# A change to a kernel

A Trainium2 kernel in Tile. Each change is traced through the code before it is run; then its result is given, and at the end why.

## The inputs

From the reference program:

~~~python
kernel_name = 'mk_gnn_resnorm_d1_gnn_r16_4ca5b6'
~~~

The reference program's inputs, by name, type and shape:

~~~text
x: float32 [3125, 768]
src: int32 [53125]
dst: int32 [53125]
edge_type_3: int32 [53125]
L0_gnn_W1: float32 [3, 768, 768]
L0_gnn_q1: float32 [768, 4]
L0_gnn_k1: float32 [768, 4]
L0_gnn_b1: float32 [768]
L0_gnn_W2: float32 [3, 768, 768]
L0_gnn_q2: float32 [768, 1]
L0_gnn_k2: float32 [768, 1]
L0_gnn_b2: float32 [768]
~~~

## The kernel

This version passes the check below. Parts that the changes do not touch are left out, as marked.

~~~python
from bisect import bisect_right
from contextlib import ExitStack
import concourse.bass as bass
import concourse.tile as tile
from concourse import mybir
from concourse._compat import with_exitstack
from concourse.masks import make_identity
F32 = mybir.dt.float32
F32R = mybir.dt.float32r
F16 = mybir.dt.float16
BF = mybir.dt.bfloat16
I32 = mybir.dt.int32
AF = mybir.ActivationFunctionType
ALU = mybir.AluOpType
AX = mybir.AxisListType
ENG = mybir.EngineType
PSUM = bass.MemoryType.PSUM
DRAM = bass.MemoryType.DRAM
P = 128
NEG_SLOPE = 0.2
EPS = 1e-16
LN_EPS = 1e-5
BIG = float(2**100)
NOWHERE = 1 << 13
REACH = 64
GRP = 8
class Counted:
    def __init__(self, engine):
        self.engine, self.cycles, self.done = engine, 0, []
    def add(self, i, to, moving):
        n = 1
        for k in to.shape[1:]:
            n *= k
        if moving.dtype == F32:
            n *= 4
            if to.shape[0] <= 32:
                n //= 4
        self.cycles += max(n, 64)
        self.done.append((self.cycles, i.ins.name))
        return i
    def matmul(self, to, weights, moving, **more):
        return self.add(self.engine.matmul(to, weights, moving, **more), to, moving)
    def transpose(self, to, a, unit):
        return self.add(self.engine.transpose(to, a, unit), to, a)
    def before(self, cycles):
        i = bisect_right(self.done, (cycles, "~"))
        return self.done[i - 1][1] if i else None
def _index(ap):
    return bass.IndirectOffsetOnAxis(ap=ap, axis=0)
SL = 17
CAP = SL * P
SLF = 14
FRONT = 256
BACK = CAP + P + 256
WINDOW = ((0,), (0,), (0,), (0, 1), (0, 1), (1,), (1,), (1,), (1, 2), (1, 2), (2,), (2,), (2, 3), (2, 3), (3,), (3,),
          (3,))
NARROW = ((0,), (0, 1), (0, 1), (1, 2), (1, 2), (2,), (2, 3), (3,), (3, 4), (3, 4), (4, 5), (4, 5), (5, 6), (5, 6),
          (6, 7), (6, 7), (7,))
WHOLE = 2
CUT = 8
STEPS2 = {"first": (8.4, 9, 9.05, 11.3, 11.35, 17.4),
          "second": (16.35, 17.5, 17.55, 19.8, 19.85, 25.9),
          "f": (-4, 5),
          "marks": 3,
          "h": (26.1, 26.45, 28.4, 28.5, 34.52, 34.6, 34.62),
          "d": ((37, 38.5, 16), (43.2, 45.2, 20), (45.5, 47, 16), (51.7, 53.7, 20)),
          "second0": (13.3, 13.35, 13.4, 13.5, 13.6, 13.65),
          "sums0": (13.45, 13.55),
          "busy": ((0.3, 40), (9.02, 12)),
          "copy": 0.1,
          "tail": 1,
          "move": 3.3,
          "warm": (9, 6),
          "w2": 17.05}
# ... lines 75 to 81 stand in the diff
          "d": ((19.5, 22.5, 7), (22.8, 26.2, 5)),
          "y": (26.6, 26.7, 26.8, 29.5, 29.6),
          "x": 30}
@with_exitstack
def kernel_body(
    ctx: ExitStack,
    tc: tile.TileContext,
    x: bass.AP,
    x_t: bass.AP,
    w1_t: bass.AP,
    src: bass.AP,
    dst: bass.AP,
    etype: bass.AP,
    layers,
    out: bass.AP,
):
    nc = tc.nc
    N, D = x.shape
    R = layers[0]["W"].shape[0]
    E = src.shape[0]
    NB = (N + P - 1) // P
    NP = NB * P
    DT = D // P
    HALF = D // 2
    l1, l2 = layers
    H1 = l1["H"]
    F1 = D // H1
    EP = 125
    ET = E // EP
    assert EP * ET == E and D % P == 0 and H1 == 4 and l2["H"] == 1 and R == 3
    RW = D + 4
    HW = RW // 2
    EARLY = 6
    GB = NB - 4
    NX = 14
    CW = F1 + 1
    LL = FRONT + E + BACK
    NK = (NB - 1) * SL + SLF
    V, S, G, T = nc.vector, nc.scalar, nc.gpsimd, Counted(nc.tensor)
    OOB = float(1 << 20)
    dram = ctx.enter_context(tc.tile_pool(name="fdram", bufs=1, space=DRAM))
    keep = ctx.enter_context(tc.tile_pool(name="keep", bufs=1))
    first_rows = {0: 0, 1: 1, 2: 2}
    ed_d = dram.tile([4, LL], F32, name="ed_d")
    dr_d = dram.tile([1, LL], BF, name="dr_d")
    tab1 = dram.tile([NP * R, RW], F32, name="ftab1")
    tab2 = dram.tile([NP * R, RW], F32, name="ftab2")
    xb_d = dram.tile([NP + P, D], F32, name="xb_d")
    q1_d = dram.tile([NP + P, H1 * R * 3], BF, name="q1_d")
    w2_d = dram.tile([R * DT * P, 2 * D], F32, name="w2_d")
    ident = keep.tile([P, P], F32, name="fident")
    make_identity(nc, ident)
    row = keep.tile([P, P], F32, name="frow")
    G.iota(row, pattern=[[1, P]], base=0, channel_multiplier=0, allow_small_or_imprecise_dtypes=True)
    col = keep.tile([P, 1], F32, name="fcol")
    G.iota(col, pattern=[[0, 1]], base=0, channel_multiplier=1, allow_small_or_imprecise_dtypes=True)
    rel3 = keep.tile([P, R, 3], F32, name="rel3")
    for r in range(R):
        V.memset(rel3[:, r, :], float(r))
    starts = keep.tile([1, 3, 32], I32, name="starts")
    V.memset(starts, 0)
    n_all = keep.tile([P, NB + 1], F32, name="n_all")
# ... lines 144 to 170 left out
    class Buffers:
        def __init__(self, more):
            w = [("W", i) for i in range(R * DT)]
            self.waiting = w[:DT] + [("x", b) for b in range(2)]
            for m in range(DT // 2, R * DT // 2):
                self.waiting += w[2 * m:2 * m + 2] + [("T", 2 * m), ("T", 2 * m + 1)]
# ... lines 177 to 214 left out
    def prepare(work, pools, wide, half):
# ... lines 216 to 234 left out
        V.tensor_scalar(dB, di, BIG, None, op0=ALU.mult)
# ... lines 236 to 246 left out
        V.scalar_tensor_tensor(rx, si, float(R), ti, op0=ALU.mult, op1=ALU.add)
# ... lines 248 to 270 left out
        V.tensor_tensor(junk, dB, win[:, REACH:ET + REACH], op=ALU.is_equal)
# ... lines 272 to 280 left out
        T.matmul(pc[:1, :2], ones, cnt, start=True, stop=True)
        V.tensor_copy(bad, pc[:1, :2])
        yield
    def times(to, a, parts):
        for f in range(DT // 2):
            for i, t in enumerate(parts):
                for c in range(2):
                    o = 32 * (2 * i + c)
                    T.matmul(to[o:o + 32, :P], a[:, DT // 2 * i + f, :], t[:, f, c * P:(c + 1) * P], start=(f == 0),
# ... lines 290 to 293 left out
    def weights_kq(buf, work, psum, kqr, kqs, split, piece, rows_out, more):
        V.memset(kqs, 0.0)
        V.tensor_copy(kqs[:, :, 0:8], kqr.rearrange("p t s h -> p t (s h)"))
        def warm(n):
            bank = psum.tile([P, 512], F32, name="bank", bufs=2)
            for _ in range(n):
                T.matmul(bank[:, :P], ident, ident, start=True, stop=True)
        parts = {}
        def turn(m):
            r, t = divmod(2 * m, DT)
            made = parts[m] = []
            if r == 0:
                for i in range(2):
                    pt = psum.tile([P, 2, 512], F32, name="pt", bufs=2)
                    for c in range(2):
                        for f in range(DT // 2):
                            T.transpose(pt[:, c, f * P:(f + 1) * P], buf["W", 2 * m + c][:, (3 * i + f) * P:(3 * i + f + 1) * P],
                                        ident)
                    made.append(pt)
            for i in range(2):
# ... lines 314 to 319 left out
                else:
                    made.append(buf["T", 2 * m + i].rearrange("p (f n) -> p f n", f=DT // 2))
            for c in (range(2) if m != 2 else (1, 0)):
                i = 2 * m + c
                hi, lo = (w[:, :, :F1] for w in heads(t + c, r))
                own = buf["W", i].rearrange("p (h f) -> p h f", h=H1)
                S.copy(hi, own)
                (V if i % 3 == 2 else G).tensor_sub(lo, own, hi.bitcast(F32))
                if i == 5:
                    split(0)
                buf.free("W", i)
        prod = {}
        def product(m):
            r, t = divmod(2 * m, DT)
            pk = psum.tile([P, 512], F32, name="bank", bufs=2)
            times(pk, kqs, parts.pop(m))
            if r > 0:
                for i in range(2):
                    buf.free("T", 2 * m + i)
            sm = work.tile([P, P], F32, name="sm", bufs=2)
            S.copy(sm, pk[:, :P])
            prod[m] = r, t, sm
        def place(r, t, sm):
            pb = psum.tile([P, 2, 512], F32, name="pt", bufs=2)
            T.transpose(pb[:, 0, :P], sm, ident)
            parts = pb[:, 0, :P].rearrange("p (g k) -> p g k", g=4)[:, :, :8]
            g = work.tile([P, 2, 8], F32, name="g16", bufs=2)
            V.tensor_copy(g, parts[:, 2:4])
            w = pb[:, 1, :16].rearrange("p (c k) -> p c k", c=2)
            V.tensor_add(w, g, parts[:, 0:2])
            k, o = divmod(r, WHOLE)
            for a, (hi, lo) in ((w[:, :, :H1], [m[:, t:t + 2, o * RW + F1:(o + 1) * RW:CW] for m in weights[k]]),
                                (w[:, :, H1:], [m[:, t:t + 2, RW + r:WB:R] for m in weights[1]])):
                V.tensor_copy(hi, a)
                V.tensor_sub(lo, a, hi.bitcast(F32))
        def placed(m):
            place(*prod.pop(m))
        warm(STEPS2["warm"][0])
        turn(0)
        turn(1)
        product(0)
        warm(STEPS2["warm"][1])
        turn(2)
        product(1)
        warm(STEPS2["warm"][1])
        placed(0)
        product(2)
        placed(1)
        placed(2)
        split(1)
        for r in range(1, R):
            m = 3 * r
            for j in range(4):
                piece()
                rows_out(1)
                if j < 3:
                    turn(m + j)
                    product(m + j)
                if j > 0:
                    placed(m + j - 1)
                if r == 1:
                    more(1)
    def base(b):
        return SLF + (b - 1) * SL if b else 0
    def slots(b):
        return SL if b else SLF
# ... lines 386 to 391 stand in the diff
        if b in first_rows:
            i = rfirst[:, first_rows[b]]
        return G.indirect_dma_start(out=to, out_offset=None, in_=tab, in_offset=_index(i[:, j:j + 1]),
                                    bounds_check=NP * R - 1, oob_is_err=False)
    reached = {}
    whole_dep = mybir.DependencyInfo(mybir.DependencyClass.Sync, mybir.DependencyReason.DATA)
    def paced(i, stage, b, j, ahead, waits=True):
        if j == 0:
            reached[stage, b] = T.cycles
        if waits and (stage, b - 1) in reached and b > 1:
            a, e = reached[stage, b - 1], reached[stage, b]
            name = T.before((e if ahead < 0 else a) + (j + ahead) * (e - a) / SL)
            tc.add_manual_dep(i.ins, name, whole_dep, reason="the gathers keep the pace of the products")
    def start(b, into):
        if b == 0:
            return 0
        if b not in into:
            into[b] = nc.sync.value_load(starts[0:1, 0, b:b + 1], min_val=0, max_val=E)
        return into[b]
    def nodes(b, t):
        if b == 0:
            return t[0:P]
        return t[bass.ds(nc.sync.value_load(starts[0:1, 1, b:b + 1], min_val=0, max_val=N), P)]
    def at(t, rw, off, ap, s):
        c = t[rw:rw + 1, bass.ds(s + (FRONT + off), 1)]
        return bass.AP(tensor=c.tensor, offset=c.offset, ap=ap)
    a_st = {}
    edge_rows = []
    c_st = {}
    xs = {}
    def c_load(work, b):
        r0 = start(b, regs)
        n = slots(b)
        nx = work.tile([P, 1], F32, name="nx", bufs=1)
        nc.sync.dma_start(nx, at(ed_d, 1, n * P, [[0, P], [1, 1]], r0))
        dw = work.tile([SL, P], F32, name="dw", bufs=1)
        nc.sync.dma_start(dw[:n], at(ed_d, 1, 0, [[P, n], [1, P]], r0))
        c_st[b] = nx, dw
    def a_load(pre, b):
        s = a_st[b] = {}
        r0 = start(b, regs)
        s["T"] = edge_rows[b % 2]
        nc.sync.dma_start(s["T"][:3 * SL], at(ed_d, 0, 0, [[LL, 3], [P, SL], [1, P]], r0))
    def s_load(b, parts):
        s = a_st[b]
        r0 = start(b, regs)
        s["sT"] = []
        a = 0
        for t in parts:
            n = min(t.shape[-1] // P, SL - a)
            nc.sync.dma_start(t[:, :n * P], at(dr_d, 0, a * P, [[0, P], [1, n * P]], r0))
            s["sT"] += [t[:, i * P:(i + 1) * P] for i in range(n)]
            a += n
        s["parts"] = [t[:, :t.shape[-1] // P * P] for t in parts]
    def q_at(b):
        a_st[b]["at"] = nodes(b, q1_d)
    def q_load(b, to):
        a_st[b]["q"] = to
        nc.sync.dma_start(to, a_st[b].pop("at"))
    def feature_rows(t):
        if t < H1:
            return [(0, t * F1, P)]
# ... lines 454 to 460 left out
        to, n = ((D, 4), (RW + D, 2))[c]
# ... lines 462 to 465 left out
    def d_products(groups, due):
        turns = 0
        for b, p in groups:
# ... lines 469 to 472 left out
            for t in range(DT):
                for s, w in ((0, 0), (0, 1), (1, 0)):
                    T.matmul(po[:, :n], xt[b][:, s, t, :], weights[k][w][:, t, f:f + n], start=(i == 0),
# ... lines 476 to 481 left out
        to = tab1[b * P * R:(b + 1) * P * R, :].rearrange("(p r) f -> p r f", r=R)
# ... lines 483 to 497 left out
    def phase1(pre, work, psum, left, due, more):
# ... lines 499 to 503 left out
        def a_index(b):
            s = st[b]
            t = s["pi"] = work.tile([P, 64], F32, name="pi", bufs=2)
            for i in range(2):
                for j in range(4):
                    V.transpose(t[32 * j:32 * j + 32, 32 * i:32 * i + 32],
                                s["T"][32 * i:32 * i + 32, 32 * j:32 * j + 32])
# ... lines 511 to 548 left out
            more = work.tile([1, 2], F32, name="more", bufs=1)
# ... lines 550 to 574 left out
        def a_q2(b):
# ... lines 576 to 579 left out
            for j in range(SL):
                T.matmul(pq[:, j // hs, (j % hs) * nq:(j % hs + 1) * nq], s["sT"][j],
# ... lines 582 to 642 left out
            ev.setdefault(n, []).append((f, a))
        TAIL = 6 * (GB - 1)
        S0 = 10
        when(8, pad_rows)
        for b in range(NB):
            c = S0 + 5 * b
            when(c - 3 if b else S0 - 1, c_load, work, b)
            when(c - 2 if b else S0 - 1, a_load, pre, b)
            when(c + 1, a_index, b)
            when(c + 2, a_index2, b)
            when(c + 1, c_next, b)
            q = max(c + 1, 6 * b + 2)
            if b < GB:
                k = (q, q, q, q + 3, q + 3, q + 4, q + 5)
            else:
                q = max(c + 2, 6 * GB + 4 + 2 * (b - GB))
                e = 6 * NB - 5 + b - GB
                k = (q, 6 * NB - 14 + b - GB, 6 * NB - 5, q + 5, e, e, e)
            for n, f in zip(k, (s_load1, q_at, q_load1, a_q, a_oh, a_q2, a_q3)):
                when(n, f, b)
            if b > 1:
                t, e = {2: (2, 4), 3: (3, 10), GB: (TAIL - 8, TAIL - 3), GB + 1: (TAIL - 7, TAIL), GB + 2: (TAIL - 6, TAIL - 2), GB + 3: (TAIL - 5, TAIL - 1)}.get(
                    b, (6 * b - 11, 6 * b - 8))
                if b > 2:
                    when(t, d_load, b)
                when(e, d_split, b)
            when(5 * b + 2, p_load, b)
            when(5 * b + 5, p_plus, b)
        when(S0 + 5 * NB, a_last)
        for i in range(R * DT):
            when(6 * (2 + i), w_load, i)
            when(6 * (2 + i) + 2, w_split, i)
        for p, (r, f, n) in enumerate(((0, 0, HW), (0, HW, D - HW), (1, 0, HW), (1, HW, D - HW))):
            when(TAIL + 4 * p + 5, second_weights, r, f, n)
        for c in range(2):
            when(TAIL + 10 + 8 * c, second_kq, c)
        for n in range(2, max(max(ev), 6 * NB) + 1):
            if n < 10:
                more(2)
            for f, a in ev.get(n, ()):
                f(*a)
            next(left, None)
            while len(due) > (n < 6 * NB - EARLY - 1):
                d_row(outs[len(outs_used) % len(outs)], work, *due.pop(0))
                outs_used.append(0)
    def w2_rows():
        return extra.rearrange("p n f -> p (n f)")[:, :DT * D].rearrange("p (t f) -> p t f", t=DT)
    def w2_load(i):
        t, p = divmod(64 * i, P)
        nc.sync.dma_start(w2_rows()[p:p + 64, t], l2["W"][WHOLE, 64 * i:64 * i + 64, :])
    def phase2(work, psum):
        bias1 = work.tile([P, F1], F32, name="fbias1", bufs=1)
        def bias_load():
            for h in range(H1):
                nc.sync.dma_start(bias1[32 * h:32 * h + 32],
                                  l1["b"][None, h * F1:(h + 1) * F1].to_broadcast([32, F1]))
        ring = [(shared, i) for i in range(9)] + [(extra, i) for i in range(NX)]
        banks[:] = [psum.tile([P, 512], F32, name=f"po{i}", bufs=1) for i in range(2)]
        rows = [work.tile([P, RW], F32, name=f"r2_{i}", bufs=1) for i in range(WHOLE)]
        tails = [work.tile([P, 4], F32, name=f"t2_{i}", bufs=1) for i in range(2)]
        for t in [t[:, D:] for t in rows] + tails:
            V.memset(t, 0.0)
            V.memset(t[:, 1:2], 1.0)
        als = [work.tile([P, SL + 2, H1], F32, name=f"al{i}", bufs=1) for i in range(2)]
        for t in als:
            V.memset(t, 0.0)
        st = {}
        blk = {}
        landed = {}
        def row_at(k):
            t, i = ring[k % len(ring)]
            return t[:, i, :]
        def gather(k):
            b, j = slot(k)
            i = gather_rows(row_at(k), tab1, b, j)
            paced(i, 2, b, j, -5.5)
            landed[b, j] = i.ins.name
        def part(b, u):
            return (0, CUT) if u == 0 else (CUT, slots(b))
        def places(b, u):
            r = range(*part(b, u))
            return [(j, WINDOW[j][0]) for j in r] + [(j, WINDOW[j][1]) for j in r if len(WINDOW[j]) > 1]
        def f_load(b, u):
            a, e = part(b, u)
            f = st["f", b, u] = exbuf.tile([H1 * (SL - CUT), W3 + 1], F32, name="f", bufs=2)
            nc.sync.dma_start(f[:H1 * (e - a)], at(ed_d, 3, a * P - REACH - 1, [[P, e - a], [0, H1], [1, W3 + 1]],
                                                   start(b, regs)))
        def alpha(b, u):
            if u == 0:
                st["a", b] = work.tile([P, SL, H1], F32, name="a", bufs=2)
            a = st["a", b]
            i, e = (0, CUT + 1) if u == 0 else (CUT + 1, slots(b))
            for i_, e_, g in stretches(ring, lambda j: base(b) + j, i, e):
                key = g.rearrange("p n (h f) -> p n h f", h=H1)[:, :, :, F1]
                V.tensor_add(a[:, i_:e_], pall[:, b, i_:e_], key)
                V.memset(key, 1.0)
            V.scalar_tensor_tensor(als[b % 2][:, 1 + i:1 + e], a[:, i:e], NEG_SLOPE, a[:, i:e], op0=ALU.mult, op1=ALU.max)
        def turn(b, u):
# ... lines 741 to 749 stand in the diff
            pa, f = st["pa", b, u], st.pop(("f", b, u))[:n]
            F = work.tile([H1 * (SL - CUT), W3], F32, name="F", bufs=1)[:n]
            V.tensor_tensor_scan(F, f[:, 0:W3], pa[:n, P - REACH:2 * P + REACH], -3e38, op0=ALU.add, op1=ALU.max)
            B = work.tile([H1 * (SL - CUT), P + REACH], F32, name="B", bufs=1)[:n]
            V.tensor_tensor_scan(B[:, ::-1], f[:, REACH + 1:W3 + 1][:, ::-1], F[:, REACH:][:, ::-1], -3e38,
                                 op0=ALU.add, op1=ALU.max)
            e = st["e", b, u] = work.tile([H1 * (SL - CUT), P], F32, name="e", bufs=2)[:n]
            V.tensor_sub(e, pa[:n, P:2 * P], B[:, :P])
            S.activation(e, e, AF.Exp)
        def back(b, u):
            e = st.pop(("e", b, u))
            n = e.shape[0]
            T.transpose(st["pa", b, u][:, 3 * P:3 * P + n], e, ident[:n, :n])
        def marks(b):
            o = st["marks", b] = work.tile([P, 24, 32], F32, name="marks", bufs=1)
            n = 0
            for u in range(2):
                at_ = places(b, u)
                i = 0
                while i < len(at_):
                    e, (j, t) = i, at_[i]
                    while e < len(at_) and at_[e] == (j + e - i, t):
                        e += 1
                    V.tensor_tensor(o[:, n + i:n + e, :], row[:, None, 32 * t:32 * t + 32].to_broadcast([P, e - i, 32]),
                                    dl[:, b, j:j + e - i, None].to_broadcast([P, e - i, 32]), op=ALU.is_equal)
                    i = e
                n += len(at_)
        def weigh(b, u):
            a, e_ = part(b, u)
            n = H1 * (e_ - a)
            sel = st["sel", b, u] = work.tile([P, 13, H1, 32], F32, name="sel", bufs=2)
            p = st.pop(("pa", b, u))[:, 3 * P:3 * P + n].rearrange("p (j h) -> p j h", h=H1)
            at_ = places(b, u)
            off = u * len(places(b, 0))
            i = 0
            while i < len(at_):
                e, j = i, at_[i][0]
                while e < len(at_) and at_[e][0] == j + e - i:
                    e += 1
                V.tensor_tensor(sel[:, i:e], st["marks", b][:, off + i:off + e, None, :].to_broadcast([P, e - i, H1, 32]),
                                p[:, j - a:j - a + e - i, :, None].to_broadcast([P, e - i, H1, 32]), op=ALU.mult)
                i = e
        def sums(b, u, part=None):
            if u == 0 and part != 1:
                blk[b] = {"acc": [None, None]}
            acc = blk[b]["acc"]
            every = sorted(places(b, 0)) + sorted(places(b, 1))
            mine = places(b, u)
            sel = st["sel", b, u]
            n = (len(mine) + 1) // 2
            for j, t in sorted(mine)[{None: slice(None), 0: slice(n), 1: slice(n, None)}[part]]:
                c = t // 2
                own = [x for x in every if x[1] // 2 == c]
                if (j, t) == own[0]:
                    acc[c] = psum.tile([P, 512], F32, name=f"acc{c}", bufs=1)
                last = [x for x in every if x[1] == t][-1]
                for h in range(H1):
                    i_ = T.matmul(acc[c][32 * h:32 * h + 32, t % 2 * CW:(t % 2 + 1) * CW], sel[:, mine.index((j, t)), h, :],
                                  row_at(base(b) + j)[:, h * CW:(h + 1) * CW], start=((j, t) == own[0]),
                                  stop=((j, t) == last), skip_group_check=True)
                    tc.declare_no_dep(i_.ins, landed[b, j], reason="the ones of this slot wait for its rows")
# ... lines 811 to 841 left out
        def busy(n):
            po = banks[0]
            for _ in range(n):
                T.matmul(po[:, :P], ident, ident, start=True, stop=True)
        def turned(s, c):
            for t in range(4):
                T.transpose(s["pt"][:, c, t * P:(t + 1) * P], s["y"][:, t, c * P:(c + 1) * P], ident)
# ... lines 849 to 890 left out
        def d_products(b):
            s = blk[b]
            hT = s["hT"]
            for p, (f, n) in enumerate(PIECES2):
                po = s["po", p] = banks[p % 2]
                i = 0
                for t in range(DT):
                    for k, w in ((0, 0), (0, 1), (1, 0)):
                        T.matmul(po[:, :n], hT[:, k, t, :], weights[0][w][:, t, f:f + n], start=(i == 0),
# ... lines 900 to 902 left out
        def d_part(b):
# ... lines 904 to 906 left out
            next(s["parts"])
# ... lines 908 to 916 left out
            s = blk[b]
            po = s.pop(("po", p))
            n = D + 1 - HW
            if p == 1:
                t = tails[b % 2]
                V.tensor_copy(t[:, 0:1], po[:, n:n + 1])
                V.tensor_copy(q2f[:, b, 0:2], po[:, n + 1:n + 3])
                nc.sync.dma_start(s["rows"][:, WHOLE, D:], t)
            if p == 3:
                V.tensor_copy(q2f[:, b, 2:3], po[:, n:n + 1])
        ev = []
        def when(k, f, *a):
            ev.append((k, len(ev), f, a))
        when(10, bias_load)
        for k, n in STEPS2["busy"]:
            when(k, busy, n)
        late = 15
        when(base(late), moves)
        for i in range(NB - 1):
            when(base(late) + STEPS2["move"] + i * (NB - 1 - late) * SL / (NB - 2), move, i + 1)
        when(NK + 1, moved_all)
        for b in range(NB):
            at_0 = base(b + 1) - SL
            when(max(at_0 + STEPS2["marks"], 0.5), marks, b)
            for u, name in enumerate(("first", "second")):
                when(max(at_0 + STEPS2["f"][u], 0.1 + 0.1 * u), f_load, b, u)
                for d, f in zip(STEPS2[name], (alpha, turn, scan, back, weigh, sums)):
                    if b > 0:
                        when(at_0 + d, f, b, u)
                if b == 0:
                    for d, f in zip(STEPS2["second0" if u else name], (alpha, turn, scan, back, weigh, sums)):
                        if u == 1 or f is not sums:
                            when(d, f, b, u)
                    if u == 0:
                        for i, d in enumerate(STEPS2["sums0"]):
                            when(d, sums, b, u, i)
            for d, f in zip(STEPS2["h"], (e_y, e_x, e_h, h_row, e_t, e_s, e_s2)):
                when(at_0 + d, f, b)
            n = 0
            for i, (a, e, m) in enumerate(STEPS2["d"]):
                for j in range(m):
                    when(at_0 + a + (e - a) * j / m, d_part, b)
                    n += 1
                    for p in range(4):
                        if n == 18 * (p + 1):
                            when(at_0 + a + (e - a) * j / m + STEPS2["copy"], d_row, b, p)
                            when(at_0 + a + (e - a) * j / m + STEPS2["tail"], d_tail, b, p)
            assert n == 72
        ev += [(k, -1, gather, (k,)) for k in range(NK)]
        ev += [(NK + 12, len(ev) + b, x_load3, (b,)) for b in range(len(xbs))]
        for i in range(D // 64):
            when(base(NB - 1) + STEPS2["w2"] + 0.3 * i, w2_load, i)
        for k, _, f, a in sorted(ev, key=lambda e: e[:2]):
            f(*a)
    def x_load3(b):
        nc.sync.dma_start(xbs[b % len(xbs)], nodes(b, xb_d))
    def phase3(work, psum):
        w2 = w2_rows()
        rows = [w.bitcast(F32).rearrange("p t w -> p (t w)").rearrange("p (n f) -> p n f", f=RW) for w in weights[0]]
        ring = [(t, i) for t in rows for i in range(DT * WA // RW)]
        ring += [(extra, i) for i in range(-(-DT * D // RW), NX)] + [(shared, i) for i in range(len(xbs), 9)]
        spare_rows = work.tile([P, 4, RW], F32, name="spare_rows", bufs=1)
        ring += [(spare_rows, i) for i in range(4)]
        als = [work.tile([P, SL + 3], F32, name=f"al2_{i}", bufs=1) for i in range(2)]
        for t in als:
            V.memset(t, 0.0)
        blk = {b: {} for b in range(NB)}
        st = {}
        stored = []
        landed = {}
        one = work.tile([P, P], F32, name="one", bufs=1)
        V.memset(one, 1.0)
        def places(b):
            w = [list(x) for x in NARROW[:slots(b)]]
            w[-1] += range(w[-1][-1] + 1, 8)
            return [(j, x[0]) for j, x in enumerate(w)] + [(j, t) for j, x in enumerate(w) for t in x[1:]]
        def runs(b):
            o = places(b)
            a = 0
            while a < len(o):
                e, (j, t) = a, o[a]
                while e < len(o) and o[e] == (j + e - a, t):
                    e += 1
                yield a, e, j, t
                a = e
        def turns(b):
            o = [[x for x in sorted(places(b)) if x[1] // 2 == t] for t in range(4)]
            return [[x[i] for x in o if i < len(x)] for i in range(max(map(len, o)))]
        def row_at(k):
            t, i = ring[k % len(ring)]
            return t[:, i, :]
        near = work.tile([P, NB, SL], F32, name="near", bufs=1)
        V.tensor_single_scalar(near, dl, 255.0, op=ALU.min)
        whole = work.tile([P, 2, NB, SL], F32, name="whole", bufs=1)
        V.tensor_scalar(whole[:, 0], rel, float(WHOLE), 256.0, op0=ALU.is_equal, op1=ALU.mult)
        V.tensor_scalar(whole[:, 1], whole[:, 0], -1.0, 256.0, op0=ALU.mult, op1=ALU.add)
        for u in range(2):
            V.tensor_add(whole[:, u], whole[:, u], near)
        n_places = max(len(places(b)) for b in range(2))
        code = work.tile([P, NB, n_places], F32, name="code", bufs=1)
        for g, b in ((slice(0, 1), 0), (slice(1, NB), 1)):
            for a, e, j, t in runs(b):
                V.tensor_single_scalar(code[:, g, a:e], whole[:, t % 2, g, j:j + e - a], -16.0 * t, op=ALU.add)
        wide = [min(x[0], 6) for x in NARROW]
        asked = work.tile([P, NB, SL], F32, name="asked", bufs=1)
        V.scalar_tensor_tensor(asked, rel, 256.0, near, op0=ALU.mult, op1=ALU.add)
        for j in range(SL):
            if wide[j]:
                V.tensor_single_scalar(asked[:, :, j], asked[:, :, j], -16.0 * wide[j], op=ALU.add)
        span = 32 + 16 * (8 - wide[SLF - 1] - 2)
        node = work.tile([P, R, span], F32, name="node", bufs=1)
        for r in range(R):
            V.tensor_single_scalar(node[:, r], row[:, :span], 256.0 * r, op=ALU.add)
        bank = psum.tile([P, 512], F32, name="bc", bufs=1)
        dense = [psum.tile([P, 512], F32, name=f"D{c}", bufs=1) for c in range(2)]
        cuts = ((0, 512), (512, D - 512))
        wanted = bank[:, 448:480]
        for k in range(2):
            V.tensor_single_scalar(wanted[:, 16 * k:16 * k + 16], row[:, :16], 256.0 * k, op=ALU.add)
        half = work.tile([P, 2], F32, name="half", bufs=1)
        hi = work.tile([P, 1], I32, name="hi", bufs=1)
        V.tensor_copy(hi, col)
        V.tensor_single_scalar(hi, hi, 16, op=ALU.bitwise_and)
        V.tensor_single_scalar(half[:, 1:2], hi, 0.0, op=ALU.is_gt)
        V.tensor_single_scalar(half[:, 0:1], hi, 0.0, op=ALU.is_equal)
        both = [work.tile([P, P], F32, name=f"both{u}", bufs=1) for u in range(2)]
        id4 = ident.rearrange("p (t s i) -> p t s i", s=2, i=16)
        for u in range(2):
            V.memset(both[u], 0.0)
            V.tensor_add(both[u].rearrange("p (t s i) -> p t s i", s=2, i=16)[:, :, u, :], id4[:, :, 0, :],
                         id4[:, :, 1, :])
        def gather(k):
            b, j = slot(k)
            i = gather_rows(row_at(k), tab2, b, j)
            paced(i, 3, b, j, 4, j % 4 == 1)
            landed[b, j] = i.ins.name
        def f_load(b):
            s = blk[b]
            s["f"] = exbuf.tile([H1 * (SL - CUT), W3 + 1], F32, name="f", bufs=2)[:SL]
            nc.sync.dma_start(s["f"], at(ed_d, 3, -REACH - 1, [[P, SL], [1, W3 + 1]], start(b, regs)))
        def a_q(b):
            s = blk[b]
            s["qd"] = work.tile([P, R, P], F32, name="qd", bufs=1)
            for r in range(R):
                S.activation(s["qd"][:, r], ident, AF.Copy, scale=q2f[:, b, r:r + 1])
        def a_q2(b):
            s = blk[b]
            pq = s["pq"] = bank
            T.matmul(pq[:, :R * P], one, s["qd"].rearrange("p r n -> p (r n)"), start=True, stop=True)
        def a_q3(b, a, e):
            s = blk[b]
            if a == 0:
                s["qe"] = work.tile([P, SL], F32, name="qe", bufs=2)
            q = s["pq"][:, :R * P].rearrange("p (r n) -> p r n", r=R)
            for j in range(a, e):
                n = span if (b == 0 and j == SLF - 1) else 32
                n0 = 16 * wide[j]
                junk = work.tile([P, R, span], F32, name="junk", bufs=2)[:, :, :n]
                V.scalar_tensor_tensor(junk, node[:, :, :n], asked[:, b, j:j + 1], q[:, :, n0:n0 + n],
                                       op0=ALU.is_equal, op1=ALU.mult, accum_out=s["qe"][:, j:j + 1])
        def a_alpha(b):
            s = blk[b]
            a = work.tile([P, SL], F32, name="a", bufs=2)
            for i, e, g in stretches(ring, lambda j: base(b) + j, 0, slots(b)):
                V.tensor_add(a[:, i:e], s["qe"][:, i:e], g[:, :, D])
            if slots(b) < SL:
                V.tensor_copy(a[:, slots(b):], s["qe"][:, slots(b):])
            al = als[b % 2]
# ... lines 1085 to 1092 stand in the diff
            F = work.tile([SL, W3], F32, name="F", bufs=1)
            V.tensor_tensor_scan(F, f[:, 0:W3], pa[:SL, P - REACH:2 * P + REACH], -3e38, op0=ALU.add, op1=ALU.max)
            B = work.tile([SL, P + REACH], F32, name="B", bufs=1)
            V.tensor_tensor_scan(B[:, ::-1], f[:, REACH + 1:W3 + 1][:, ::-1], F[:, REACH:][:, ::-1], -3e38,
                                 op0=ALU.add, op1=ALU.max)
            s["e"] = work.tile([SL, P], F32, name="e", bufs=2)
            V.tensor_sub(s["e"], pa[:SL, P:2 * P], B[:, :P])
        def a_exp(b):
            e = blk[b]["e"]
            S.activation(e, e, AF.Exp)
        def a_back(b):
            s = blk[b]
            T.transpose(s["pa"][:, 3 * P:3 * P + SL], s["e"], ident[:SL, :SL])
        def marks(b):
            n = len(places(b))
            o = blk[b]["marks"] = work.tile([P, 32, 32], F32, name="marks", bufs=2)
            V.tensor_tensor(o[:, :n], wanted[:, None, :].to_broadcast([P, n, 32]),
                            code[:, b, :n, None].to_broadcast([P, n, 32]), op=ALU.is_equal)
        def weigh(b):
            o = blk[b]["marks"]
            p = blk[b]["pa"][:, 3 * P:3 * P + SL]
            at_ = places(b)
            a = 0
            while a < len(at_):
                e, j = a, at_[a][0]
                while e < len(at_) and at_[e][0] == j + e - a:
                    e += 1
                u = o[:, a:e]
                V.tensor_tensor(u, u, p[:, j:j + e - a, None].to_broadcast([P, e - a, 32]), op=ALU.mult)
                a = e
        def sums(b, i):
            s = blk[b]
            if i == 0:
                s["acc"] = [psum.tile([P, 2, 512], F32, name=f"acc{u}", bufs=1) for u in range(2)]
            at_ = places(b)
            for o in turns(b)[i:i + 1]:
                for c in range(2):
                    for j, w in o:
                        u = w % 2
                        t = w // 2
                        own = [x for x in sorted(at_) if x[1] == w]
                        m = T.matmul(s["acc"][u][32 * t:32 * t + 32, c, :HALF + 2 * c], s["marks"][:, at_.index((j, w)), :],
                                     row_at(base(b) + j)[:, c * HALF:][:, :HALF + 2 * c], start=((j, w) == own[0]),
                                     stop=((j, w) == own[-1]))
                        tc.declare_no_dep(m.ins, landed[b, j], reason="the scores of this slot wait for its rows")
        def r_own(b, c):
            s = blk[b]
            if c == 0:
                s["A"] = work.tile([P, 2, HALF], F32, name="A", bufs=1)
            S.activation(s["A"][:, c], s["acc"][0][:, c, :HALF], AF.Identity, scale=half[:, 1:2])
        def r_other(b, c):
            s = blk[b]
            V.scalar_tensor_tensor(s["A"][:, c], s["acc"][1][:, c, :HALF], half[:, 0:1], s["A"][:, c],
                                   op0=ALU.mult, op1=ALU.add)
        def r_zc(b):
            s = blk[b]
            s["z"] = work.tile([P, 2], F32, name="z", bufs=2)
            for u in range(2):
                V.tensor_copy(s["z"][:, u:u + 1], s["acc"][u][:, 1, HALF + 1:HALF + 2])
        def r_z(b):
            s = blk[b]
            for u in range(2):
                T.matmul(bank[:, 384:385], both[u], s["z"][:, u:u + 1], start=(u == 0), stop=(u == 1))
# ... lines 1156 to 1174 left out
        def r_turn(b, c):
            s = blk[b]
            for t in range(3):
                T.transpose(dense[c][:, t * P:(t + 1) * P], s["A"][:, c, t * P:(t + 1) * P], ident)
# ... lines 1179 to 1190 left out
        def d_part(b):
# ... lines 1192 to 1194 left out
            next(s["parts"])
        def d_products(b):
            s = blk[b]
            for to, (f, n) in zip(dense, cuts):
                if split(b):
                    for i, (a, w) in enumerate(((ATs[0], w2h), (ATs[1], w2h), (ATs[0], w2l))):
                        for t in range(DT):
                            T.matmul(to[:, :n], a[:, t * P:(t + 1) * P], w[t][:, f:f + n], start=(i + t == 0),
# ... lines 1203 to 1205 left out
                for t in range(DT):
                    T.matmul(to[:, :n], s["AT"][:, t * P:(t + 1) * P], w2[:, t, f:f + n], start=(t == 0),
                             stop=(t == DT - 1))
                    yield
        def windows():
            lim = work.tile([P, 2, SL], F32, name="lim", bufs=1)
            for j in range(SL):
                assert {w // 2 for w in NARROW[j]} <= set(WINDOW[j])
# ... lines 1214 to 1226 left out
        def windows2(out_):
            T.matmul(bank[:1, 384:385], out_, rel3[:, 1, 0:1], start=True, stop=True)
# ... lines 1229 to 1258 left out
        def e_out(b):
# ... lines 1260 to 1274 left out
            if b > 0:
                tc.add_manual_dep(i.ins, stored[-1].name, whole_dep, reason="the next group's rows go over this one's")
# ... lines 1277 to 1280 left out
        for b in range(NB):
# ... lines 1282 to 1305 left out
            assert n == 2 * DT * each
# ... lines 1307 to 1317 left out
    with tc.manual_schedule():
        with tc.tile_pool(name="share", bufs=1) as pool:
# ... lines 1320 to 1324 left out
            with tc.tile_pool(name="wbuf", bufs=1) as wbuf:
                weights[0] = [wbuf.tile([P, DT, WA], F32R, name=f"wa{s}") for s in "HL"]
                with tc.tile_pool(name="wrest", bufs=1) as wrest, tc.tile_pool(name="pre", bufs=1) as pre:
# ... lines 1328 to 1333 left out
                    for i in range(2):
                        edge_rows.append(pre.tile([64, P], F32, name=f"T{i}"))
# ... lines 1336 to 1338 left out
                    def more(n):
                        for _ in range(n):
                            next(bits, None)
                    with tc.tile_pool(name="work0", bufs=1) as work, tc.tile_pool(
                        name="psum0", bufs=1, space=PSUM
                    ) as psum:
# ... lines 1345 to 1359 left out
                        weights_kq(buf, work, psum, kqr, kqs, split, lambda: next(left), rows_out, more)
# ... lines 1361 to 1387 left out
):
# ... lines 1389 to 1398 left out
    assert EP * ET == E and D % P == 0
# ... lines 1400 to 1402 left out
    assert GG * GJ == ET
    dram = ctx.enter_context(tc.tile_pool(name="dram", bufs=1, space=DRAM))
    const = ctx.enter_context(tc.tile_pool(name="const", bufs=1))
    wpool = ctx.enter_context(tc.tile_pool(name="wpool", bufs=1))
    ident = const.tile([P, P], F32, name="ident")
    make_identity(nc, ident)
    ident16 = const.tile([P, P], BF, name="ident16")
    nc.vector.tensor_copy(ident16, ident)
    row = const.tile([P, P], F32, name="row")
    nc.gpsimd.iota(row, pattern=[[1, P]], base=0, channel_multiplier=0,
                   allow_small_or_imprecise_dtypes=True)
# ... lines 1414 to 1422 left out
    def load_weights(ly):
        H = ly["H"]
# ... lines 1425 to 1435 left out
    def attention_weights(ly, w, kq, work, psum):
        H = ly["H"]
        for r in range(R):
            for t in range(DT):
                wT = work.tile([P, DT, P], F32, name="wT")
                for g in range(2):
                    pt = psum.tile([P, 512], F32, name="pt")
                    for j in range(3):
                        nc.tensor.transpose(pt[:, j * P:(j + 1) * P], w[:, t, r, g, j * P:(j + 1) * P], ident)
# ... lines 1445 to 1450 left out
    def table_rows(ly, work):
        H = ly["H"]
# ... lines 1453 to 1457 left out
    def dense(ly, block, w, rows, tab, qtab, work, psum, before=None):
        H = ly["H"]
# ... lines 1460 to 1465 left out
        for b in range(NB):
# ... lines 1467 to 1471 left out
            for g in range(2):
                pt = psum.tile([P, 512], F32, name="pt")
                for j in range(3):
                    nc.tensor.transpose(pt[:, j * P:(j + 1) * P], xb[:, (3 * g + j) * P:(3 * g + j + 1) * P], ident)
# ... lines 1476 to 1561 left out
        to = prep.tile([EP, ET], I32, name="to")
        nc.vector.scalar_tensor_tensor(to, lo, float(NS), hi, op0=ALU.mult, op1=ALU.add)
# ... lines 1564 to 1587 left out
        nc.vector.scalar_tensor_tensor(last, sb, float(P), last, op0=ALU.mult, op1=ALU.add)
        nc.vector.tensor_scalar(dest, last, col, None, op0=ALU.add)
        return scattered
    def read_slots(prep, psum, scattered):
# ... lines 1592 to 1596 left out
        for k0 in range(0, NSP, P):
# ... lines 1598 to 1600 left out
            nc.tensor.transpose(pd[:m, :], dl[:, k0:k0 + m], ident)
# ... lines 1602 to 1606 left out
    def edges(ly, tab, qtab, agg, work, psum):
        H = ly["H"]
# ... lines 1609 to 1626 left out
        def scores(k):
            s = st[k]
            al = work.tile([P, H], F32, name="al", bufs=7)
            nc.vector.tensor_add(al, s["g"][:, RW - H:RW], s["q"][:, :H])
            nc.vector.scalar_tensor_tensor(al, al, NEG_SLOPE, al, op0=ALU.mult, op1=ALU.max)
# ... lines 1632 to 1637 left out
            s.update(al=al, sT=sT, pen=pen, sel=sel)
        def by_node(k):
            s = st[k]
            pa = psum.tile([P, H, P], F32, name="pa", bufs=2)
            for h in range(H):
                nc.tensor.matmul(pa[:, h, :], s["al"][:, h:h + 1].to_broadcast([P, P]), ident, is_transpose=True,
                                 start=(h == 0), stop=False, skip_group_check=True)
            nc.tensor.matmul(pa, ident16, s["pen"][:, None, :].to_broadcast([P, H, P]), start=False, stop=True,
                             skip_group_check=True)
            s.update(pa=pa)
        def maxima(k):
            s = st[k]
            tm = work.tile([P, H], F32, name="tm", bufs=2)
            nc.vector.tensor_reduce(tm, s["pa"], AX.X, ALU.max)
# ... lines 1652 to 1665 left out
        def weights(k):
            s = st[k]
            ex = work.tile([P, H], F32, name="ex", bufs=3)
            nc.vector.tensor_sub(ex, s["al"], s["pm"])
# ... lines 1670 to 1720 left out
    def per_node(ly, n, a, plus, work):
        H = ly["H"]
# ... lines 1723 to 1764 left out
    with tc.tile_pool(name="ework", bufs=2) as work, tc.tile_pool(name="epsum", bufs=2, space=PSUM) as psum:
        w2, kq2 = load_weights(l2)
        edges(l1, tab1, qtab1, agg1, work, psum)
    with tc.tile_pool(name="dwork2", bufs=2) as work, tc.tile_pool(name="dpsum2", bufs=2, space=PSUM) as psum:
# ... lines 1769 to 1785 left out
    with tc.tile_pool(name="ework2", bufs=2) as work, tc.tile_pool(name="epsum2", bufs=2, space=PSUM) as psum:
# ... lines 1787 to 1845 left out
~~~

## The check

Each version is built for the chip and then run in the instruction-level simulator with its race detector on. The run must end, and the outputs must be finite and agree with the reference within bounds. A version can fail by a data race, a semaphore race, a deadlock, NaN or inf, wrong values, a read of memory that it has not written, or a refusal by the build. The simulator fills memory that was never written with NaN and refuses most reads of bytes that still belong to an earlier tile. Tile gives a tile its slot at its first write; tiles of one tag take their slots in the order in which the code first writes them, while other ready work may be reordered; a deadlock over slots is found when the kernel is built. The race detector takes semaphore waits and drains, with what follows from them, as order. Queue order serves between TensorE's matmuls and transposes, except in the row-tile case below; on another engine it does not order a compute instruction's write after an earlier compute instruction's read, whatever the distance. It also counts as data races, when nothing orders them, two engines on one PSUM bank and 32-partition quadrant, reads included; two matmuls from different row tiles of one tiling mode into one bank and quadrant; and two Pool instructions in which different Q7 cores both read or both write the same 16 partitions, the cores being counted from each operand's start partition. A wait on an engine's compute instruction covers its earlier compute instructions. Most reads of SBUF or PSUM bytes last written under another tensor's name are refused, padding included.

## Change 1, to the kernel above

~~~diff
--- before.py
+++ after.py
@@ -75,7 +75,7 @@
 STEPS3 = {"f": -13,
           "marks": -5,
           "q": (-19, -17.27, -3.5, -2),
-          "s": (1.9, 2.2, 2.35, 2.4, 5.6, 5.7, 9.5),
+          "s": (1.9, 3.0, 3.05, 3.1, 5.6, 5.7, 9.5),
           "round": 0.9,
           "r": (16.7, 16.7, 16.72, 16.75, 19.25, 19.3, 16.71, 16.73, 20.5, 20.6),
           "t": (16.74, 16.78),
@@ -386,6 +386,8 @@
     def slot(k):
         return divmod(k - SLF + SL, SL) if k >= SLF else (0, k)
     W3 = P + 2 * REACH
+    def reached_cols():
+        return (P - REACH, range(P - REACH, P)), (P, range(P)), (2 * P, range(REACH))
     regs = {}
     def gather_rows(to, tab, b, j):
         i = ridx[:, b]
@@ -741,9 +743,10 @@
             a, e = part(b, u)
             n = H1 * (e - a)
             pa = st["pa", b, u] = psum.tile([P, 512], F32, name=f"pa{u}", bufs=1)
-            for c in range(3):
-                T.transpose(pa[:n, c * P:(c + 1) * P],
-                            als[b % 2][:, a + c:e + c].rearrange("p j h -> p (j h)"), ident)
+            for f, p in reached_cols():
+                c = f // P
+                T.transpose(pa[:n, f:f + len(p)], als[b % 2][p.start:p.stop, a + c:e + c].rearrange("p j h -> p (j h)"),
+                            ident[p.start:p.stop, p.start:p.stop])
         def scan(b, u):
             a, e_ = part(b, u)
             n = H1 * (e_ - a)
@@ -1085,8 +1088,10 @@
             V.scalar_tensor_tensor(al[:, 1:SL + 1], a, NEG_SLOPE, a, op0=ALU.mult, op1=ALU.max)
         def a_turn(b):
             pa = blk[b]["pa"] = psum.tile([P, 512], F32, name="pa", bufs=1)
-            for c in range(3):
-                T.transpose(pa[:SL, c * P:(c + 1) * P], als[b % 2][:, c:c + SL], ident)
+            for f, p in reached_cols():
+                c = f // P
+                T.transpose(pa[:SL, f:f + len(p)], als[b % 2][p.start:p.stop, c:c + SL],
+                            ident[p.start:p.stop, p.start:p.stop])
         def a_scan(b):
             s = blk[b]
             pa, f = s["pa"], s["f"]
~~~

### Trace

1. The diff, hunk by hunk.
- Hunk 1: `STEPS3["s"]` entries 2 to 4 move from 2.2, 2.35, 2.4 to 3.0, 3.05, 3.1. This alters only the issue position of three phase 3 steps.
- Hunk 2: `reached_cols()` returns (64, range(64,128)), (128, range(0,128)) and (256, range(0,64)), with P=128 and REACH=64.
- Hunk 3: phase 2 `turn` transposes three partition ranges of `als[b % 2]` into PSUM tags `pa0`/`pa1` (one bank each, bufs=1), with a sliced `ident`.
- Hunk 4: phase 3 `a_turn` does the same into tag `pa`.

2. Hunk 3 by hand. `c = f // P` gives 64//128=0, 128//128=1 and 256//128=2, the same values of c as before.
- b=0, u=0: part=(0,8), n=32.
 - T1: out `pa[:32, 64:128]`, in `als[0][64:128, 0:8]` as [64,32], `ident[64:128, 64:128]`.
 - T2: out `pa[:32, 128:256]`, in `als[0][0:128, 1:9]` as [128,32], full `ident`.
 - T3: out `pa[:32, 256:320]`, in `als[0][0:64, 2:10]` as [64,32], `ident[0:64, 0:64]`.
- b=0, u=1: part=(8,14), n=24. The column ranges are the same, on partitions 0..23.
- b=1 and every later b, u=1: part=(8,17), n=36. The highest index is e+c=19, equal to `SL + 2`=19, so it is in bounds.

3. Are the values right? The old T1 put als partition p at column p for p in 0..127. The new T1 puts partitions 64..127 at columns 64..127, which is the same mapping. The old T3 put partition p at column 256+p, and the new T3 keeps that for p<64. The diagonal sub-blocks of `ident` are identities of size 64, so the arithmetic is unchanged.

4. Does anything read the columns that are no longer written, 0..63 and 320..383? `scan` reads `pa[:n, P - REACH:2 * P + REACH]`, columns 64..319, and `pa[:n, P:2 * P]`. `back` writes `pa[:, 3 * P:3 * P + n]`, and `weigh` reads exactly that range. Every read column lies in 64..319 or from 384 up, and each is written under the same tile before it is read. No unwritten read arises in the printed lines.

5. Are the operands legal? The data and the identity both start at partition 64 in T1 and at 0 in T3. The output starts at PSUM partition 0. The Trainium skill, "TensorE: Matmul & The Clock Gate", states that the row tile follows from where the SBUF operands start and the column tile from where the output starts, at 0/32/64/96. T1 is therefore at row 64, column 0, and T3 at row 0, column 0. Both positions are allowed. All dtypes are F32, and each output lies within one 2 KiB bank, with the last column at 320 of 512. No ground for a refusal appears here.

6. Do the narrower transposes disturb accumulation bits? Each transpose writes its own columns once and nothing accumulates onto them. Clearing the written-bits leaves the data in place, so T1's columns survive T2 and T3.

7. Do T1 and T3 collide on the bank? Before the change all three transposes had 128 contraction rows and used the full row range. Now:
- T1 has 64 rows and occupies array rows 64..127.
- T3 has 64 rows and occupies array rows 0..63.
- Both have the same n output partitions, so they share one tiling mode (64 rows by the same column size) and sit in different row tiles.
- Both write the same tile `pa`, `[P, 512]` F32, which is one bank. Both write partitions 0..n-1, so quadrant 0 is shared on every trip, and quadrant 1 as well when n=36.

The Trainium skill, "PSUM — Partial Sum Buffer", states that different row tiles may not access the same bank at the same time and that software must synchronise them. It also reports the collision error as measured for two TensorE writes from different row tiles of one tiling mode into one bank and quadrant. Disjoint columns (64..127 against 256..319) give no protection, because the rule goes by bank and quadrant, not by address.

8. What orders T1 before T3? The loop body holds only `T.transpose(...)`. `Counted.transpose` records cycles and a name and adds no dependency. No `add_manual_dep` makes these instructions wait: `paced` makes gathers wait on TensorE, not TensorE on itself. Tile gives two TensorE instructions queue order only, and the check does not accept queue order across row tiles.

Could another wait cover T1? T3's input `als` is written by `alpha` on VectorE, issued before `turn`. That VectorE write cannot have waited on T1, which comes after it. T2 also waits only on VectorE's write and on the release of the `pa` slot, both of which predate T1. The three transposes are issued back to back inside one call under `manual_schedule`, so no instruction that waits on T1's completion lies between them.

T2 is in the 128-row mode and follows T1 by queue order. That is issue order, not a semaphore wait or a drain, so it makes no accepted chain from T1 to T3. The pair is unordered, first at b=0, u=0 (`turn` at step 9) and again on every later call.

9. Hunk 4. T1 writes `pa[:17, 64:128]` from `als[..][64:128, 0:17]`, and T3 writes `pa[:17, 256:320]` from `als[..][0:64, 2:19]`. The bound is `SL + 3`=20. `a_scan` reads columns 64..319, and `a_back` and `weigh` use 384..400, all written. The same two 64-row tiles write quadrant 0 of one bank with no wait between them, which repeats the fault of step 8 later in the run.

10. Hunk 1. The order within `s` stays ascending: 1.9, 3.0, 3.05, 3.1, 5.6, 5.7, 9.5. Producers within that chain are therefore still traced before their consumers. The lines that map these numbers to functions (1282 to 1305) are left out, so the interleaving with other steps cannot be traced.

11. Pacing. `Counted.add` counts F32 output columns times 4, divided by 4 when the output has at most 32 partitions, with a floor of 64. For n≤32, T1 and T3 now count 64 in place of 128, and for n=36 they count 256 in place of 512. `T.before` still returns an already traced instruction, so each manual edge points backwards in trace order and forms no cycle. The data dependencies of the gathers do not come from these edges.

12. Weighing. Values, bounds, written columns and operand positions all close. The row-tile pair in phase 2 `turn` does not: two 64-row transposes at rows 64 and 0 write the same bank and quadrant with only queue order between them, on every schedule. The phase 3 copy comes second. The remaining doubts are that the detector might accept the full-height T2 as a separator, or that the build might object to the sliced transpose. No printed line supports either. The forecast is a PSUM bank conflict, reported as a data race at the first `turn`.

Verdict before the run: it fails with a data race (chance of passing: 17 in 100).

### Result

The version failed with a data race.

~~~text
PsumBankConflict: PSUM bank conflict (core 0): PE WRITE(pa0_6314) and the earlier PE WRITE(pa0_6314) both use PSUM bank 2, partitions 0-31, and nothing orders them: the earlier instruction is PE instruction #3766 and engine PE is only synchronized with PE instructions through #3725. PSUM collision: two Tensor Engine matmuls from different row tiles (stationary operands at SBUF partitions 64 and 0, tiling mode 64x128) write the same PSUM bank quadrant (partitions 0-31 and 0-31) without ordering. The PE array runs different row tiles of one tiling mode concurrently; on trn2 this is NRT error 1004 (PSUM_COLLISION) at 4 or more fp32 columns per matmul and silently wrong sums at 1-2 columns.
Prior Instruction I-6315 :  PE Matmult wait:S[DVE_49]>=1074 out=[dt.float32@pa0_6314_set+64:[[512, 32], [1, 64]]] in=[dt.float32@fident_67_set+8256:[[128, 64], [1, 64]], dt.float32@al0_6222_set+4864:[[76, 64], [1, 32]]] start_tensor_calc=True stop_tensor_calc=True is_transpose=True tile_size=(64, 32) tile_position=(64, 0) 
Current Instruction I-6317 :  PE Matmult out=[dt.float32@pa0_6314_set+256:[[512, 32], [1, 64]]] in=[dt.float32@fident_67_set:[[128, 64], [1, 64]], dt.float32@al0_6222_set+8:[[76, 64], [1, 32]]] start_tensor_calc=True stop_tensor_calc=True is_transpose=True tile_size=(64, 32) tile_position=(0, 0)  update:S[PE_49]+=43
~~~

## Trying a fix

Step 7 of the trace found this. I-6315 is its T1, at tile position (64, 0) and column 64. I-6317 is T3, at (0, 0) and column 256. Both write `pa0`, bank 2, partitions 0-31. Phase 3 `a_turn` repeats the pair. The repair tried here leaves no two row tiles of one mode.

~~~diff
--- before.py
+++ after.py
@@ -746,6 +746,6 @@
             for f, p in reached_cols():
                 c = f // P
-                T.transpose(pa[:n, f:f + len(p)], als[b % 2][p.start:p.stop, a + c:e + c].rearrange("p j h -> p (j h)"),
-                            ident[p.start:p.stop, p.start:p.stop])
+                T.matmul(pa[:n, f:f + len(p)], als[b % 2][:, a + c:e + c].rearrange("p j h -> p (j h)"),
+                         ident[:, p.start:p.stop], start=True, stop=True)
         def scan(b, u):
             a, e_ = part(b, u)
@@ -1091,6 +1091,6 @@
             for f, p in reached_cols():
                 c = f // P
-                T.transpose(pa[:SL, f:f + len(p)], als[b % 2][p.start:p.stop, c:c + SL],
-                            ident[p.start:p.stop, p.start:p.stop])
+                T.matmul(pa[:SL, f:f + len(p)], als[b % 2][:, c:c + SL], ident[:, p.start:p.stop],
+                         start=True, stop=True)
         def a_scan(b):
             s = blk[b]
~~~

Each product now contracts all 128 rows, so no two row tiles remain. Columns of `ident` select the edges, and only columns 64 to 319 are written, as the change wanted. The counted cycles match the failing version. New risks are a NaN or infinity in one row of `als`, which an ordinary product would spread, and a fault from the moved steps of `STEPS3` that the first failure hid. `sums` already needs finite rows, so passing is likelier. Chance of passing: 77 in 100.

The patched version passed the check.

The run confirms that the full-height products build, run without a conflict and keep the outputs within bounds; the patched version was not run on a chip. The patch cures the fault in `turn` and `a_turn`. It gives up the 64-row operands and the transpose mode, and keeps the narrower columns. "`sums` already needs finite rows" does not cover the phase 2 keys: `alpha` adds them into `a`, from which `als` is made, and then overwrites them with `V.memset(key, 1.0)` before `sums` reads the rows.

## Why change 1 failed

Two TensorE writes from different row tiles of one tiling mode may not reach one PSUM bank and quadrant without order, and queue order does not supply it. The message and the Trainium skill, "PSUM — Partial Sum Buffer", both say so. Before the change all the transposes of `turn` were 128 rows high, so queue order sufficed.

A chip is at risk where two such writes overlap: at the widths used here the message gives error 1004. The runs do not settle whether the full-height transpose between them keeps them apart on silicon.

The trace in hindsight. The forecast was right. Steps 7 and 8 decided it, naming the pair, the tile, the quadrant and the first trip.

Both doubts of step 12 are settled: the build accepted the sliced transposes, and the full-height transpose between the pair did not count as order. The message names the tiling mode 64x128 while the instructions print `tile_size=(64, 32)`; step 7's shared 64-row mode holds either way.

Step 10 stopped at left-out lines without guessing. Step 4 covered printed readers only. The second place, step 9, was not reached by the failing run, and the patched version no longer has its pair of row tiles.

To carry over. When a change narrows TensorE transposes or matmuls to partition slices with different start partitions, check whether two row tiles of one tiling mode write the same PSUM bank and quadrant. Disjoint columns and queue order do not protect such a pair, and the check does not take a full-height instruction between them as order.
